# A change to a kernel

A Trainium2 kernel in raw Bass. Each change is traced through the code before it is run; then its result is given, and at the end why.

## The inputs

From the reference program:

~~~python
kernel_name = 'mk_metaformer_d4_conv_nhwc256_r4_afb31f'
~~~

The reference program's inputs, by name, type and shape:

~~~text
x: float32 [16, 16, 16, 64]
L0_conv_w1: float32 [64]
L0_conv_b1: float32 [1]
L0_conv_w2: float32 [64]
L0_conv_b2: float32 [1]
L0_conv_w3: float32 [64]
L0_conv_b3: float32 [1]
L0_ffn_attention_mask: float32 [8, 1, 1, 1024]
L0_ffn_wr: float32 [64, 1]
L0_ffn_br: float32 [1]
L0_ffn_w1: float32 [64, 256]
L0_ffn_b1: float32 [256]
L0_ffn_w2: float32 [256, 64]
L0_ffn_b2: float32 [64]
L1_conv_om_kernel: float32 [3, 3, 64, 27]
L1_conv_om_bias: float32 [27]
L1_conv_kernel: float32 [576, 64]
L1_conv_bias: float32 [64]
L1_ffn_gate_w: float32 [64, 8]
L1_ffn_gate_b: float32 [8]
L1_ffn_W1: float32 [8, 64, 128]
L1_ffn_b1: float32 [8, 128]
L1_ffn_W2: float32 [8, 128, 64]
L1_ffn_b2: float32 [8, 64]
L2_conv_W: float32 [64, 64]
L2_ffn_router_w: float32 [8, 64]
L2_ffn_w1: float32 [8, 64, 64]
L2_ffn_b1: float32 [8, 64]
L2_ffn_w2: float32 [8, 64, 64]
L2_ffn_b2: float32 [8, 64]
L3_conv_w: float32 [64, 64, 3, 3]
L3_conv_b: float32 [64]
L3_conv_u1: complex64 [64, 1, 1, 1]
L3_conv_u2: complex64 [1, 64, 1, 1]
L3_conv_u3: complex64 [1, 1, 3, 1]
L3_ffn_Wr: float32 [64, 8]
L3_ffn_br: float32 [8]
L3_ffn_ln_g: float32 [8, 64]
L3_ffn_ln_b: float32 [8, 64]
L3_ffn_W1: float32 [8, 64, 256]
L3_ffn_b1: float32 [8, 256]
L3_ffn_W2: float32 [8, 256, 64]
L3_ffn_b2: float32 [8, 64]
~~~

## The kernel

This version passes the check below. Parts that the changes do not touch are left out, as marked.

~~~python
from contextlib import ExitStack
import concourse.bass as bass
from concourse import mybir
F32 = mybir.dt.float32
F32R = mybir.dt.float32r
BF16 = mybir.dt.bfloat16
I32 = mybir.dt.int32
ALU = mybir.AluOpType
ACT = mybir.ActivationFunctionType
AX = mybir.AxisListType
P = 128
C = 64
IMG = 16
NT = 4
BLK = NT * P
PIX = IMG * IMG
E = 8
NB = 8
TAPS = 9
KEEP = PIX // 2 - 1
# ... lines 21 to 26 left out
SPLIT0 = {0: 0, 1: 8, 2: 16, 3: 24, 5: 32, 6: 40, 7: 48}
MOE = {3: 8, 5: 4, 7: 16}
CHUNK0 = {1: 0, 3: 16, 5: 80, 7: 112}
MOE0 = {3: 0, 5: 8, 7: 16}
# ... lines 31 to 36 stand in the diff
    if s == 5:
        return [(c,) for c in range(MOE[s])]
    return [(c, c + 1) for c in range(0, MOE[s], 2)]
def weight_of(s, c):
# ... lines 41 to 46 left out
def metaformer(nc, a, out):
    ctx = ExitStack()
    with ctx:
        def sb(name, shape, dt=F32):
            return ctx.enter_context(nc.sbuf_tensor(name, shape, dt))
        def sem(name):
            return ctx.enter_context(nc.semaphore(name))
        banks = ctx.enter_context(nc.psum_tensor("banks", [P, 8, 512], F32))
        bank = [banks[:, i, :] for i in range(8)]
# ... lines 56 to 58 left out
        VT = [sb(f"VT{u}", [C, BLK]) for u in range(2)]
        VS = [sb(f"VS{u}", [P, BLK], F32R) for u in range(2)]
        region = sb("region", [P, 2 * NT * TAPS * C])
        scratch = sb("scratch", [P, 4096])
        def view(t, start, dims):
            size = 1
            for d in dims:
                size *= d
            ap = t[:, start:start + size]
            if len(dims) == 2:
                return ap.rearrange("p (a b) -> p a b", a=dims[0])
            return ap.rearrange("p (a b c) -> p a b c", a=dims[0], b=dims[1])
        VP = [sb(f"VP{u}", [P, 2, IMG + 2, IMG + 2], F32R) for u in range(2)]
        yt = sb("yt", [P, PIX])
# ... lines 73 to 76 left out
        ident = sb("ident", [P, P])
        fold_quads = sb("fold_quads", [2 * QUAD, QUAD])
        identb = sb("identb", [P, P], BF16)
        ones = sb("ones", [P, PIX])
        neghalf = sb("neghalf", [P, NT])
        euler = sb("euler", [P, NT * E])
        prio = sb("prio", [P, NT, E])
        before = sb("before", [P, 2, PIX])
# ... lines 85 to 102 left out
        Ex = view(scratch, 4 * BLK, (NT, PIX))
# ... lines 104 to 108 left out
        junk = sb("junk", [P, PIX])
# ... lines 110 to 112 left out
        wrow = sb("wrow", [P, BLK])
        wcol = sb("wcol", [P, NT])
        above = sb("above", [P, NT])
        tied = sb("tied", [P, NT])
# ... lines 117 to 129 stand in the diff
        hats = sb("hats", [P, 2, NT * TAPS, IMG])
        rest = sb("rest", [P, 2, NT * TAPS, IMG])
        offs = sb("offs", [P, NT, 2 * TAPS])
        HB = [sb(f"HB{u}", [P, NT * TAPS, HAT], BF16) for u in range(2)]
        HT = sb("HT", [HAT, 2, 2, BLK], BF16)
        XR = sb("XR", [P, 3, BLK])
        S = view(scratch, 0, (3, 2, BLK))
# ... lines 137 to 146 stand in the diff
        wgrow = sb("wgrow", [E, C])
        lng = sb("lng", [E, 2, C])
        lngT = sb("lngT", [P, 2, E])
        hid = view(scratch, 0, (4, BLK))
        lg = sb("lg", [P, NT, E])
        ex = sb("ex", [P, NT, E])
        mx = sb("mx", [P, NT])
        sc = sb("sc", [P, NT, E])
        oh1 = sb("oh1", [P, NT, E])
        oh2 = sb("oh2", [P, NT, E])
        l2 = sb("l2", [P, NT, E])
        zz = sb("zz", [P, NT])
        m2 = sb("m2", [P, NT])
        ex2 = sb("ex2", [P, NT])
        cwf = sb("cwf", [P, NT, E])
# ... lines 162 to 168 stand in the diff
        We = sb("We", [P, C])
        VM = [sb(f"VM{u}", [P, PIX]) for u in range(2)]
        ya = sb("ya", [P, PIX])
        ssq = sb("ssq", [P, NT])
        inv2 = [sb(f"inv2{u}", [P, NT]) for u in range(2)]
        relu = [view(region, 2 * BLK * u, (2, BLK)) for u in range(2)]
        sim = [view(region, 2 * BLK * (2 + u), (2, BLK)) for u in range(2)]
        tval = [sb(f"tval{u}", [P, NT, C]) for u in range(2)]
        Ko = sb("Ko", [C, C, TAPS])
        Ki = sb("Ki", [C, TAPS, C])
        Ki_cols = sb("Ki_cols", [P, TAPS, 2, C], F32R)
        c6b = sb("c6b", [P, C])
        ct = sb("ct", [P, BLK])
# ... lines 182 to 207 left out
        w_loaded = sem("w_loaded")
        w2_zeroed = sem("w2_zeroed")
        vec_step = sem("vec_step")
        pool_step = sem("pool_step")
# ... lines 212 to 217 stand in the diff
        v_turned = sem("v_turned")
        vt_ready = sem("vt_ready")
        var2_ready = sem("var2_ready")
        rstd2_ready = sem("rstd2_ready")
# ... lines 222 to 287 left out
        def bcast(ap, n):
            return row(ap).to_broadcast([n, ap.shape[0]])
# ... lines 290 to 296 left out
        loads = [
# ... lines 298 to 302 left out
            (b1[3][:], a["L1_ffn_b1"].rearrange("e h -> h e")),
            (wgrow[:], a["L2_ffn_router_w"]),
            (b1[5][0:C], a["L2_ffn_b1"].rearrange("(n v) h -> v h n", v=2)[0]),
            (b1[5][C:P], a["L2_ffn_b1"].rearrange("(n v) h -> v h n", v=2)[1]),
            (c6b[:], bcast(a["L3_conv_b"], P)),
            (Wg[7][:], a["L3_ffn_Wr"]), (bg[7][:], bcast(a["L3_ffn_br"], P)),
            (lng[:, 0, :], a["L3_ffn_ln_g"]), (lng[:, 1, :], a["L3_ffn_ln_b"]),
            (W2[7][:].rearrange("h (e j) c -> h e j c", j=2), a["L3_ffn_W2"].rearrange("e (j h) c -> h e j c", j=2)),
            (b1[7][:].rearrange("h (e j) -> h e j", j=2), a["L3_ffn_b1"].rearrange("e (j h) -> h e j", j=2)),
# ... lines 312 to 317 left out
        for rows in (slice(0, C), slice(C, P)):
# ... lines 319 to 348 left out
        def _(sp):
# ... lines 350 to 356 left out
            for dst, src in loads:
                sp.dma_start(dst, src).then_inc(w_loaded, 16)
            with sp.Fori(0, NB) as b:
                sp.wait_ge(block_done, b + (7 * NB + 1 + CREDIT))
                sp.dma_start(out_v[:, bass.ds(b * NT, NT), :], X[:, bass.ds(b * NT, NT), :]).then_inc(stored, 16)
            sp.wait_ge(stored, 16 * NB)
        @block.gpsimd
        def _(pool):
            steps = [0]
            def link(ins):
                steps[0] += 1
                ins.then_inc(pool_step, 1)
                pool.wait_ge(pool_step, steps[0])
# ... lines 370 to 408 left out
            pool.nop().then_inc(consts_ready, 1)
# ... lines 410 to 415 left out
            def sum3(out, v):
                part = [v[:, :, j] if len(v.shape) == 3 else v[:, :, :, j] for j in range(3)]
# ... lines 418 to 445 left out
            def seg1(n):
# ... lines 447 to 452 left out
                pool.nop().then_inc(ch_req, 1)
# ... lines 454 to 467 left out
            def seg2(n):
# ... lines 469 to 474 left out
                pool.nop().then_inc(ch_req, 1)
# ... lines 476 to 478 left out
            def inverse(j, norm, scale):
                if scale is None:
                    link(pool.tensor_scalar(factor(11), norm, 1e-12, None, ALU.add))
                else:
                    link(pool.tensor_scalar(factor(11), norm, scale, 1e-12, ALU.mult, ALU.add))
                link(pool.tensor_tensor(factor(j), factor(11), minus1[:], ALU.pow))
            def seg3(n):
# ... lines 486 to 499 left out
                pool.tensor_scalar(Mm[:].rearrange("p r k -> p (r k)"), msum[:, 0:2 * TAPS], factor(10), None, ALU.mult)
                pool.tensor_scalar(vc[:, 0], dc[:, 1, 0], factor(3), None, ALU.mult)
                pool.tensor_scalar(vc[:, 1], dc[:, 1, 1], factor(3), -1.0, ALU.mult, ALU.mult)
                link(pool.tensor_scalar(va[:], au[:], scl[0:C, 9:10], None, ALU.mult))
                pool.nop().then_inc(ch_req, 1)
            def rewind():
                pool.sem_clear(pool_step)
                steps[0] = 0
            pool.wait_ge(first_loaded, 16 * (2 + len(first_loads)))
            link(pool.tensor_scalar(vb[:, 1:2], vb[:, 1:2], -1.0, None, ALU.mult))
            link(pool.tensor_copy(vc[:], ubc[:].rearrange("p h r -> p r h")))
            pool.nop().then_inc(ch_req, 1)
            pool.wait_ge(ch_act, 2)
            link(pool.tensor_copy(Mm[:].rearrange("p r k -> p (r k)"), msum[:, 0:2 * TAPS]))
            rewind()
            def sigma():
# ... lines 516 to 520 left out
                pool.tensor_tensor(invsig[:], factor(0), factor(1), ALU.mult).then_inc(sig_ready, 1)
# ... lines 522 to 536 left out
            def body(i, s, s_next, wrap):
                for u in range(2):
# ... lines 539 to 541 left out
                    if s not in MOE and first_half:
# ... lines 543 to 545 left out
                    if s in MOE and (u == 0 or not wrap):
# ... lines 547 to 551 left out
                    if s in MOE and first_half:
                        seg1(step)
                    if first_half:
                        seg2(step)
                    if s not in (0, 1) and second_half:
                        seg3(step)
                    if second_half:
# ... lines 559 to 564 stand in the diff
                    powers(MOE0[s], s)
# ... lines 566 to 571 stand in the diff
                trips(pool, s, body)
        @block.scalar
        def _(act):
            def copy_turned(dst, ready):
                for h in range(2):
                    ins = act.activation(dst.rearrange("c (m h n) -> c m h n", m=2, h=2)[:, :, h, :],
                                         bank[6][h * C:(h + 1) * C, 0:2 * P].rearrange("c (m n) -> c m n", m=2), ACT.Copy)
# ... lines 579 to 583 left out
            def prep_router(b, s, u):
                act.wait_ge(v_turned, b + (NB * s + 1 + CREDIT))
                if s == 4:
                    act.activation(VM[u][:], bank[6][:, 0:PIX], ACT.Copy).then_inc(vt_ready, 1)
# ... lines 588 to 615 left out
            def gate_stage(i, s, s_next, wrap):
                for u in range(2):
                    b = i * 2 + u
                    act.wait_ge(a_bias, b + 1)
                    for t in range(NT):
                        ins = act.activation(Ex[:, t, :], bank[2 * u][:, (t // 2) * PIX:(t // 2 + 1) * PIX], ACT.Exp,
# ... lines 622 to 630 left out
            def hidden(i, u, s, c, func, bias):
                per = 2 if s == 1 else MOE[s]
# ... lines 633 to 667 left out
            def ht_out(g, slot, taps):
                act.wait_ge(ht_psum, g + 1)
                act.activation(HT[:, slot, 0:taps, :].rearrange("r k n -> r (k n)"),
                               bank[7][0:HAT, 0:taps * BLK // 2].bitcast(BF16), ACT.Copy).then_inc(ht_ready, 1)
# ... lines 672 to 739 left out
            def gelus(i, u, s, unit):
                per = MOE[s]
                for c in unit:
# ... lines 743 to 746 left out
                    act.activation(hid[:, c % 4, :], bank[c % 2][:, :], ACT.Gelu, bias=b1[s][:, w:w + 1]).then_inc(h_ready, 1)
            def cw_out(m):
                act.wait_ge(cw_turned, m + 1)
                act.activation(cwT[:], bank[4][0:2 * E, :], ACT.Copy).then_inc(cwt_ready, 1)
            def wide_out(p, j):
                act.wait_ge(wide_psum, p + 1)
# ... lines 753 to 758 stand in the diff
            def expert_stage(i, s, s_next, wrap):
                units = units_of(s)
                for u in range(2):
                    m = i * 2 + (MOE0[s] + u)
                    p = i * (2 * PAIRS) + (PAIR0[s] + u * PAIRS)
# ... lines 764 to 790 left out
            def attention_stage(i, s, s_next, wrap):
                for u in range(2):
# ... lines 793 to 795 left out
                    act.activation(ya[:], bank[4 + u][:, 0:PIX], ACT.Copy).then_inc(ya_ready, 1)
# ... lines 797 to 814 left out
            for s, stage in enumerate((expert_stage, attention_stage, expert_stage, conv_stage, expert_stage), 3):
                if s in MOE:
# ... lines 817 to 823 left out
        def _(pe):
            pe.sem_inc(v_turned, CREDIT)
            pe.sem_inc(l2_done, 4)
            pe.sem_inc(s_used, 3)
            pe.wait_ge(consts_ready, 2)
            pe.wait_ge(first_loaded, 16 * (2 + len(first_loads)))
# ... lines 830 to 847 stand in the diff
                ins.then_inc(ch_pe, 1)
            def contract(vec):
                m = bank[6][:, 280:280 + 2 * TAPS]
                pe.matmul(m, vec[:, 0:1].to_broadcast([C, P]), U[:, 0:2, :].rearrange("p r k -> p (r k)"),
                          start=True, stop=False)
                pe.matmul(m, vec[:, 1:2].to_broadcast([C, P]), U[:, 1:3, :].rearrange("p r k -> p (r k)"),
# ... lines 854 to 858 left out
            def slot2(n):
# ... lines 860 to 862 left out
                times(lambda k: Ki[:, k, :], vb)
# ... lines 864 to 868 left out
            pe.wait_ge(set_vec, 1)
            pe.wait_ge(ch_req, 1)
            times(lambda k: Ki[:, k, :], vb)
# ... lines 872 to 874 left out
            def turn_v(b, s, u):
# ... lines 876 to 880 left out
                for m in range(2):
                    ins = pe.transpose(bank[6][:, m * P:(m + 1) * P], V[u][:, 2 * m:2 * m + 2, :].rearrange("p t c -> p (t c)"),
                                       ident[:])
                ins.then_inc(v_turned, 1)
            def turn_xn(b, s, u):
                if s == 7:
                    pe.wait_ge(xn_ready, b + 1)
                    pe.wait_ge(vt_ready, b + (NB * s + 1))
                    for m in range(2):
                        ins = pe.transpose(bank[6][:, m * P:(m + 1) * P], XN[:, 2 * m:2 * m + 2, :].rearrange("p t c -> p (t c)"),
                                           ident[:])
# ... lines 892 to 895 left out
            def prep_ahead(part, i, u, s, s_next, wrap):
                if u == 0 and s_next < 8:
                    part(i * 2 + 2 - wrap, s_next, 0)
                elif u == 1 and not wrap:
                    part(i * 2 + 3, s, 1)
            def exact(out, hi, lo, u):
                pe.matmul(out, hi, VS[u][:], start=True, stop=False)
                return pe.matmul(out, lo, VS[u][:], start=False, stop=True)
# ... lines 904 to 927 left out
            def topk_stage(i, s, s_next, wrap):
                for u in range(2):
# ... lines 930 to 933 left out
                    for c in range(2):
                        pe.wait_ge(h_ready, i * 4 + (2 * u + c + 1))
                        exact(bank[c][:, :], W1_hi[1][:, c, :], W1_lo[1][:, c, :], u).then_inc(h_psum, 1)
# ... lines 937 to 951 left out
            def offsets(v):
                om = pair(OFFS_PAIR)[0:2 * QUAD, 0, :]
                for k in range(TAPS):
                    ins = pe.matmul(om, OMK_cols[:, k, :, :].rearrange("p j f -> p (j f)"), window(v, slice(0, 2), k),
# ... lines 956 to 962 left out
            def turn_output(dst):
                for h in range(2):
                    ins = pe.transpose(dst.rearrange("p (m h c) -> p h m c", m=2, h=2)[:, h], yt[:, h * P:(h + 1) * P], ident[:])
                ins.then_inc(y_turned, 1)
            def z_tile(v, t):
                n = TAPS * C // 2
                for h in range(2):
                    for j, kernel in enumerate((KC_hi, KC_lo)):
# ... lines 971 to 984 left out
            def gather(n, k, v):
                pe.wait_ge(s_ready, n + 1 + 3)
                for h in range(2):
                    for m in range(2):
                        ins = pe.matmul(bank[1][m * C:(m + 1) * C, 0:PIX], Z[v][:, 2 * m + h, k * C:(k + 1) * C],
                                        S[:, k % 3, h, m * PIX:(m + 1) * PIX], start=(k == 0 and h == 0),
# ... lines 991 to 996 stand in the diff
                pe.wait_ge(omt_ready, 1)
                turn_offsets()
                pe.wait_ge(emask_ready, 1)
# ... lines 1000 to 1018 left out
            def deform_stage(i, s, s_next, wrap):
                for u in range(2):
# ... lines 1021 to 1115 left out
                    turn_output(bank[1][:, PIX:2 * PIX])
                    if not wrap:
                        turn_offsets()
            def logits(m, s, u):
                for t in range(NT):
                    v = VT[u][:, t * P:(t + 1) * P] if s == 7 else tokens(u, t)
                    ins = pe.matmul(bank[7][:, E * t:E * (t + 1)], v, Wg[s][:], start=True, stop=True)
                ins.then_inc(logits_ready, 1)
            def warm(out, count):
                for _ in range(count):
                    pe.matmul(out, ident[:], before[:].rearrange("p t n -> p (t n)"), start=True, stop=True)
            def first(i, u, s, unit):
                per = MOE[s]
                for c in unit:
# ... lines 1130 to 1132 left out
                    exact(bank[c % 2][:, :], W1_hi[s][:, w, :], W1_lo[s][:, w, :], u % 2).then_inc(h_psum, 1)
            def second(i, u, s, q):
                per, units = MOE[s], units_of(s)
                unit = units[q]
                j = pair_of(s, unit[0])
                p = i * (2 * PAIRS) + (PAIR0[s] + u * PAIRS + j)
# ... lines 1139 to 1149 left out
            def turn_cw(m, p, u):
                pe.wait_ge(cw_ready, m + 1)
                pe.wait_ge(wide_copied, p + 1)
                for t in range(NT):
                    ins = pe.transpose(bank[4][0:2 * E, t * P:(t + 1) * P], cw[u][:, t, :].bitcast(F32), ident[:])
# ... lines 1155 to 1166 left out
                                    start=True, stop=True)
                ins.then_inc(out_psum, 1)
            def expert_start(s):
                if s == 7:
# ... lines 1171 to 1182 stand in the diff
                units = units_of(s)
                for u in range(2):
                    b = i * 2 + u
                    m = b + MOE0[s]
                    p = i * (2 * PAIRS) + (PAIR0[s] + u * PAIRS)
                    more = u == 0 or not wrap
                    for q, unit in enumerate(units):
# ... lines 1190 to 1192 left out
                        if q + 1 < len(units):
                            first(i, u, s, units[q + 1])
# ... lines 1195 to 1212 left out
                    if more:
                        turn_cw(m + 1, p + PAIRS, 1 - u)
                        if s == 7:
                            pe.wait_ge(xt_ready, b + 2)
                        first(i, u + 1, s, units[0])
                    turn_back(b, m, s, u)
            def attention_products(u):
                image = [slice(m * C, (m + 1) * C) for m in range(2)]
                for h in range(2):
                    for m in range(2):
                        ins = pe.matmul(bank[2 * u + m][:, h * PIX:(h + 1) * PIX], VM[u][image[m], h * P:(h + 1) * P],
# ... lines 1224 to 1234 left out
            def attention_stage(i, s, s_next, wrap):
                for u in range(2):
# ... lines 1237 to 1245 left out
                    for j in range(2):
                        for m in range(2):
                            ins = pe.matmul(bank[4 + u][m * C:(m + 1) * C, 0:PIX], tval[u][:, 2 * m + j, :],
                                            sim[u][:, m, j * PIX:(j + 1) * PIX], start=(j == 0), stop=(j == 1),
# ... lines 1250 to 1253 left out
                    for h in range(2):
                        ins = pe.transpose(bank[4 + u][:, PIX + h * P:PIX + (h + 1) * P], ya[:, h * P:(h + 1) * P], ident[:])
                    ins.then_inc(y_ready, 1)
            def convolve(b, u):
                pe.wait_ge(vp_ready, b + (NB + 1))
                pe.wait_ge(yt_ready, b + (NB - 1))
                for k in range(TAPS):
                    ins = pe.matmul(bank[4 + u][:, :], Ki_cols[:, k, :, :].rearrange("p j o -> p (j o)"),
                                    window(u, slice(0, 2), k), start=(k == 0), stop=(k == TAPS - 1))
# ... lines 1263 to 1266 left out
            def conv_stage(i, s, s_next, wrap):
                for u in range(2):
# ... lines 1269 to 1273 left out
                    pe.matmul(bank[2 + u][:, PIX:PIX + 1], ones[0:C, 0:P], ones[0:C, 0:1], start=True, stop=True)
# ... lines 1275 to 1280 left out
            for s, stage in enumerate((gate_stage, topk_stage, deform_stage, expert_stage, attention_stage,
# ... lines 1282 to 1286 left out
                elif s in MOE:
                    expert_start(s)
                elif s == 0:
                    gate_start(s)
                elif s == 4:
                    attention_start(s)
                elif s == 6:
# ... lines 1294 to 1300 stand in the diff
        def _(vec):
            steps = [0]
            def mark(ins):
                steps[0] += 1
                ins.then_inc(vec_step, 1)
            def settle():
                vec.wait_ge(vec_step, steps[0])
            def link(ins):
                mark(ins)
                settle()
            def rewind():
                if steps[0]:
                    settle()
                vec.sem_clear(vec_step)
                steps[0] = 0
# ... lines 1316 to 1322 left out
            for j, k in enumerate((0, 2, 3)):
                w = gcol[:, k:k + 1].to_broadcast([P, P])
                link(vec.tensor_copy(rep_hi[:, j, :], w))
                mark(vec.tensor_tensor(rep_lo[:, j, :], w, rep_hi[:, j, :].bitcast(F32), ALU.subtract))
            mark(vec.tensor_tensor(fold[:], ident[:, 0:C], ident[:, C:P], ALU.add))
            one_of = [ident[0:2 * E, v * E:(v + 1) * E].rearrange("r (e o) -> r e o", o=1).to_broadcast([2 * E, E, C])
                      for v in range(2)]
            mark(vec.tensor_tensor(select[:].rearrange("r j (v c) -> r (j v) c", v=2), one_of[0], one_of[1], ALU.add))
            mark(vec.tensor_tensor(fold_quads[:], ident[0:2 * QUAD, 0:QUAD], ident[0:2 * QUAD, QUAD:2 * QUAD], ALU.add))
# ... lines 1332 to 1337 left out
            mark(vec.tensor_copy(Ki[:, 0:8, :].rearrange("i k o -> i (k o)"), bank[0][0:C, :]))
            mark(vec.tensor_copy(Ki[:, 8, :], bank[1][0:C, 0:C]))
            settle()
            vec.nop().then_inc(set_vec, 1)
# ... lines 1342 to 1377 stand in the diff
                settle()
                for t in range(NT):
                    mark(vec.bn_aggr(moments[:, t, :], stats[:, t, :]))
                settle()
                vec.tensor_scalar(vareps[:], moments[:, :, 1], eps, None, ALU.add).then_inc(ready, 1)
            def prep_stats(b, s):
                if s == 0 and not isinstance(b, int):
                    vec.wait_ge(x_loaded, 16 * (NB - 2))
                stats_of(lambda t: X[:, bass.ds(b * NT + t, 1), :].rearrange("p o c -> p (o c)"), EPS_OF[s], var_ready)
            def prep_norm(b, s, u):
                vec.wait_ge(rstd_ready, b + (NB * s + 1))
                vec.wait_ge(v_turned, b + (NB * s + 1))
                for t in range(NT):
                    place = 2 * (t % 2) + t // 2 if s == 4 else t
                    ins = vec.tensor_scalar(V[u][:, place, :], X[:, bass.ds(b * NT + t, 1), :].rearrange("p o c -> p (o c)"),
                                            moments[:, t, 0:1], rstd[:, t:t + 1], ALU.subtract, ALU.mult)
                ins.then_inc(v_ready, 1)
                if s == 7:
# ... lines 1396 to 1400 left out
                    for t in range(NT):
                        ins = vec.tensor_scalar(XN[:, t, :], V[u][:, t, :], moments[:, t, 0:1], rstd[:, t:t + 1],
                                                ALU.subtract, ALU.mult)
                    ins.then_inc(xn_ready, 1)
            def prep_split(b, s, u):
                if s in SPLIT0:
                    vec.wait_ge(hi_ready, b + (SPLIT0[s] + 1))
                    for h in range(2):
                        part = [VS[u][j * C:(j + 1) * C].rearrange("c (m h n) -> c m h n", m=2, h=2)[:, :, h, :] for j in range(2)]
                        v = bank[6][h * C:(h + 1) * C, 0:2 * P].rearrange("c (m n) -> c m n", m=2)
                        ins = vec.tensor_tensor(part[1], v, part[0].bitcast(F32), ALU.subtract)
                    ins.then_inc(xt_ready if s == 7 else vt_ready, 1)
            def ahead(part, i, u, s, s_next, wrap):
# ... lines 1414 to 1419 left out
                if part is prep_stats:
                    part(b, s2)
                else:
                    part(b, s2, u)
            def xblock(b):
                return X[:, bass.ds(b * NT, NT), :]
            def gate_stage(i, s, s_next, wrap):
                for u in range(2):
                    b = i * 2 + u
                    rows = bank[2 * u][:, :].rearrange("p (m n) -> p m n", m=2)
                    vec.wait_ge(a_rows, b + 1)
                    mark(vec.tensor_reduce(rowmax[:], rows, AX.X, ALU.max))
                    mark(vec.tensor_reduce(rowmin[:], rows, AX.X, ALU.min))
                    mark(vec.tensor_scalar(x1[:], bank[4 + u][:, 0:NT], gbias[:, 1:2], None, ALU.add))
                    settle()
                    mark(vec.tensor_scalar(hi1[:], rowmax[:], gbias[:, 0:1], None, ALU.add))
                    mark(vec.tensor_scalar(lo1[:], rowmin[:], gbias[:, 0:1], None, ALU.add))
                    mark(vec.tensor_scalar(xb1[:], x1[:], gbias[:, 0:1], None, ALU.mult))
                    settle()
                    for m in range(2):
                        mark(vec.tensor_scalar(phi[:, 2 * m:2 * m + 2], x1[:, 2 * m:2 * m + 2], hi1[:, m:m + 1], None, ALU.mult))
                        mark(vec.tensor_scalar(plo[:, 2 * m:2 * m + 2], x1[:, 2 * m:2 * m + 2], lo1[:, m:m + 1], None, ALU.mult))
                    settle()
                    link(vec.tensor_tensor(phi[:], phi[:], plo[:], ALU.max))
                    vec.tensor_tensor(ebias[:], xb1[:], phi[:], ALU.subtract).then_inc(a_bias, 1)
                    ahead(prep_stats, i, u, s, s_next, wrap)
                    vec.wait_ge(a_exp, b + 1)
                    for t in range(NT):
                        m = t // 2
                        mark(vec.scalar_tensor_tensor(junk[:], bank[2 * u + 1][:, m * PIX:(m + 1) * PIX], gbias[:, 2:3],
                                                      Ex[:, t, :], ALU.add, ALU.mult, accum_out=num[:, t:t + 1]))
                        settle()
                    link(vec.reciprocal(den[:], den[:]))
                    vec.tensor_tensor(feats[:], num[:], den[:], ALU.mult).then_inc(a_feat, 1)
# ... lines 1454 to 1456 left out
                    for t in range(NT):
                        xt = X[:, bass.ds(b * NT + t, 1), :].rearrange("p o c -> p (o c)")
                        ins = vec.scalar_tensor_tensor(xt, V[u][:, t, :], gate[:, t:t + 1], xt, ALU.mult, ALU.add)
# ... lines 1460 to 1463 left out
                    rewind()
            def topk_stage(i, s, s_next, wrap):
                for u in range(2):
# ... lines 1467 to 1469 left out
                    for t in range(NT):
                        mark(vec.scalar_tensor_tensor(Ex[:, t, 0:P], wrow[:, t * P:(t + 1) * P], 1.0, ident[:],
                                                      ALU.mult, ALU.mult, accum_out=wcol[:, t:t + 1]))
# ... lines 1473 to 1496 left out
            def hats_distances(b):
# ... lines 1498 to 1504 left out
                vec.nop().then_inc(dist_ready, 1)
                link(vec.tensor_scalar(mask[:], emask[:], 1.0, 0.5, ALU.add, ALU.mult))
                mark(vec.reciprocal(mask[:], mask[:]))
            def hats_masked(b):
# ... lines 1509 to 1513 left out
                vec.nop().then_inc(hat_ready, 1)
            def hats_rest(g, v):
# ... lines 1516 to 1520 left out
                vec.nop().then_inc(hat_ready, 1)
# ... lines 1522 to 1527 left out
            def products(n, k, p):
# ... lines 1529 to 1532 left out
                vec.tensor_tensor(S[:, k % 3], pair(p), xr, ALU.mult).then_inc(s_ready, 1)
            def deform_start(s):
# ... lines 1535 to 1542 left out
                rewind()
            def deform_stage(i, s, s_next, wrap):
                for u in range(2):
# ... lines 1546 to 1576 left out
                    vec.tensor_scalar(yt[:], bank[1][:, 0:PIX], kcb[:], None, ALU.add).then_inc(yt_ready, 1)
                    vec.wait_ge(y_turned, b + 1)
                    vec.tensor_tensor(xblock(b), xblock(b), bank[1][:, PIX:2 * PIX].rearrange("p (t c) -> p t c", t=NT),
                                      ALU.add).then_inc(block_done, 1)
                    rewind()
                    vec.wait_ge(block_done, b + (NB * s + 1 + CREDIT))
            def wide(ap):
                return ap.rearrange("p (t o) -> p t o", o=1).to_broadcast([P, NT, E])
            def choose(m, s):
                vec.wait_ge(logits_ready, m + 1)
                raw = bank[7][:, 0:NT * E].rearrange("p (t e) -> p t e", t=NT)
                if s != 5:
                    link(vec.tensor_tensor(sc[:], raw, bg[s][:].rearrange("p (o e) -> p o e", o=1).to_broadcast([P, NT, E]),
                                           ALU.add))
                    raw = sc[:]
                link(vec.tensor_reduce(mx[:], raw, AX.X, ALU.max))
                link(vec.tensor_tensor(lg[:], raw, wide(mx[:]), ALU.subtract))
                if s == 3:
                    vec.nop().then_inc(lg_ready, 1)
                link(vec.scalar_tensor_tensor(sc[:], lg[:], 0.0, prio[:], ALU.is_equal, ALU.mult))
                link(vec.tensor_reduce(mx[:], sc[:], AX.X, ALU.max))
                link(vec.tensor_tensor(oh1[:], sc[:], wide(mx[:]), ALU.is_equal))
                link(vec.scalar_tensor_tensor(l2[:], oh1[:], -1e30, lg[:], ALU.mult, ALU.add))
                link(vec.tensor_reduce(m2[:], l2[:], AX.X, ALU.max))
                if s != 3:
                    vec.nop().then_inc(lg_ready, 1)
                link(vec.tensor_tensor(oh2[:], l2[:], wide(m2[:]), ALU.is_equal))
                link(vec.tensor_tensor(sc[:], oh2[:], prio[:], ALU.mult))
                link(vec.tensor_reduce(mx[:], sc[:], AX.X, ALU.max))
                link(vec.tensor_tensor(oh2[:], sc[:], wide(mx[:]), ALU.is_equal))
            def weigh(m, s, u):
                vec.wait_ge(ex_ready, m + 1)
                if s == 3:
# ... lines 1610 to 1612 left out
                    link(vec.tensor_tensor(oh1[:], oh1[:], ex[:], ALU.mult))
                else:
                    mark(vec.tensor_scalar(zz[:], ex2[:], 1.0, None, ALU.add))
                    link(vec.tensor_tensor(oh2[:], oh2[:], wide(ex2[:]), ALU.mult))
                    mark(vec.reciprocal(zz[:], zz[:]))
                    link(vec.tensor_tensor(oh1[:], oh1[:], oh2[:], ALU.add))
                link(vec.tensor_tensor(cwf[:], oh1[:], wide(zz[:]), ALU.mult))
                link(vec.tensor_copy(cw[u][:, :, 0:E], cwf[:]))
                vec.tensor_tensor(cw[u][:, :, E:2 * E], cwf[:], cw[u][:, :, 0:E].bitcast(F32), ALU.subtract).then_inc(cw_ready, 1)
            def weight(i, j, s, u):
                per = MOE[s]
                last = max(c for c in range(per) if pair_of(s, c) == j)
                p = i * (2 * PAIRS) + (PAIR0[s] + u * PAIRS + j)
                vec.wait_ge(l2_done, i * (2 * per) + (CHUNK0[s] + u * per + last + 1 + 4))
                vec.wait_ge(wide_copied, p + 2)
                vec.scalar_tensor_tensor(weighted[:] if j else summed[u][:], bank[2 + j % 2][:, :], b2[s][:, j:j + 1],
                                         cwide[:, j, :], ALU.add, ALU.mult).then_inc(pair_used, 1)
                if j:
                    vec.wait_ge(pair_used, p + (PAIR_CREDIT + 1))
                    add = vec.tensor_tensor(summed[u][:], summed[u][:], weighted[:], ALU.add)
                    if j < PAIRS - 1:
                        link(add)
                    else:
# ... lines 1636 to 1645 stand in the diff
                    b = i * 2 + u
                    m = b + MOE0[s]
                    more = u == 0 or not wrap
                    ahead(prep_stats, i, u, s, s_next, wrap)
# ... lines 1650 to 1664 left out
                    rewind()
                    vec.wait_ge(block_done, b + (NB * s + 1 + CREDIT))
            def attention_values(b, u):
                link(vec.tensor_tensor(tmp[:], V[u][:], V[u][:], ALU.mult))
# ... lines 1669 to 1672 left out
                for m in range(2):
                    inv = inv2[u][:].rearrange("p (h m o) -> p h m o", m=2, o=1)[:, :, m].to_broadcast([P, 2, C])
                    ins = vec.tensor_tensor(tval[u][:, 2 * m:2 * m + 2, :],
                                            bank[7 if m == 0 else 6][:, 256:256 + P].rearrange("p (t c) -> p t c", t=2), inv, ALU.mult)
                ins.then_inc(tval_ready, 1)
            def scale_of(u):
                return inv2[u][:].rearrange("p (t o) -> p t o", o=1).to_broadcast([P, NT, C])
            def attention_stage(i, s, s_next, wrap):
                for u in range(2):
# ... lines 1682 to 1687 left out
                    turned = bank[4 + u][:, PIX:2 * PIX].rearrange("p (h m c) -> p h m c", h=2, m=2)
                    link(vec.tensor_tensor(tmp[:].rearrange("p (m h) c -> p h m c", m=2), turned,
                                           inv2[u][:].rearrange("p (h m o) -> p h m o", m=2, o=1).to_broadcast([P, 2, 2, C]), ALU.mult))
                    vec.tensor_tensor(xblock(b), xblock(b), tmp[:], ALU.add).then_inc(block_done, 1)
                    ahead(prep_split, i, u, s, s_next, wrap)
                    rewind()
                    vec.wait_ge(block_done, b + (NB * s + 1 + CREDIT))
            def conv_stage(i, s, s_next, wrap):
                for u in range(2):
# ... lines 1697 to 1700 left out
                    link(vec.tensor_tensor(tmp[:], xblock(b), c6b[:].rearrange("p (o c) -> p o c", o=1).to_broadcast([P, NT, C]),
# ... lines 1702 to 1704 left out
                    vec.scalar_tensor_tensor(xblock(b), bank[2 + u][:, 0:PIX].rearrange("p (t c) -> p t c", t=NT),
                                             invsig[:, 0:1], tmp[:], ALU.mult, ALU.add).then_inc(block_done, 1)
                    ahead(prep_norm, i, u, s, s_next, wrap)
                    ahead(prep_split, i, u, s, s_next, wrap)
                    rewind()
# ... lines 1710 to 1713 left out
            rewind()
            for s, stage in enumerate((gate_stage, topk_stage, deform_stage, expert_stage, attention_stage,
# ... lines 1716 to 1718 left out
                elif s in MOE:
                    expert_start(s)
                else:
                    if s == 1:
                        later_weights()
# ... lines 1724 to 1728 left out
                    rewind()
# ... lines 1730 to 1732 left out
def kernel(**inputs):
# ... lines 1734 to 1739 left out
    for name, value in inputs.items():
# ... lines 1741 to 1752 left out
~~~

## The check

Each version is built for the chip and then run in the instruction-level simulator with its race detector on. The run must end, and the outputs must be finite and agree with the reference within bounds. A version can fail by a data race, a semaphore race, a deadlock, NaN or inf, wrong values, a read of memory that it has not written, or a refusal by the build. The simulator fills memory that was never written with NaN and refuses most reads of bytes that still belong to an earlier tile. The race detector takes semaphore waits and drains, with what follows from them, as order. Queue order serves between TensorE's matmuls and transposes, except in the row-tile case below; on another engine it does not order a compute instruction's write after an earlier compute instruction's read, whatever the distance. It also counts as data races, when nothing orders them, two engines on one PSUM bank and 32-partition quadrant, reads included; two matmuls from different row tiles of one tiling mode into one bank and quadrant; and two Pool instructions in which different Q7 cores both read or both write the same 16 partitions, the cores being counted from each operand's start partition. A wait on an engine's compute instruction covers its earlier compute instructions. Most reads of SBUF or PSUM bytes last written under another tensor's name are refused, padding included.

## Change 1, to the kernel above

~~~diff
--- before.py
+++ after.py
@@ -31,6 +31,8 @@
 PAIRS = E // 2
 PAIR0 = {3: 0, 5: 32, 7: 64}
 STEP0 = {0: 0, 1: 4, 2: 8, 5: 16}
+W1_SLICES = {1: 2, 3: E, 5: E // 2, 7: 2 * E}
+SPLITS = {2: 2, 3: 16, 7: 20}
 CREDIT = 2
 PAIR_CREDIT = 4
 def units_of(s):
@@ -117,13 +119,14 @@
         coef = sb("coef", [P, NT])
         XV = sb("XV", [P, NT, C])
         tmp = sb("tmp", [P, NT, C])
-        OMK = view(scratch, 0, (TAPS, 3 * TAPS))
+        cwide_rows = sb("cwide", [P, PAIRS * BLK])
+        OMK = view(cwide_rows, 1536, (TAPS, 3 * TAPS))
         OMK_cols = sb("OMK_cols", [P, TAPS, 2, QUAD], F32R)
         omb = sb("omb", [2 * QUAD, 1])
         omt = sb("omt", [2 * QUAD, BLK])
-        KC = view(scratch, 256, (TAPS, C))
         KC_hi = sb("KC_hi", [P, TAPS * C], F32R)
         KC_lo = sb("KC_lo", [P, TAPS * C], F32R)
+        KC = sb("KC", [P, TAPS, C])
         kcb = sb("kcb", [P, 1])
         emask = sb("emask", [P, NT, TAPS])
         mask = sb("mask", [P, NT, TAPS])
@@ -137,10 +140,10 @@
         Z = [view(region, u * NT * TAPS * C, (NT, TAPS * C)) for u in range(2)]
         Wg = {3: sb("Wg3", [P, E]), 5: sb("Wg5", [P, E]), 7: sb("Wg7", [C, E])}
         bg = {3: sb("bg3", [P, E]), 7: sb("bg7", [P, E])}
-        W1 = {1: view(region, 0, (2, P)), 3: view(region, 256, (E, P)), 5: view(region, 1280, (E // 2, P)),
-              7: view(region, 1792, (2 * E, P))}
-        W1_hi = {s: sb(f"W1_hi{s}", [P, W1[s].shape[1], P], F32R) for s in W1}
-        W1_lo = {s: sb(f"W1_lo{s}", [P, W1[s].shape[1], P], F32R) for s in W1}
+        W1_hi = {s: sb(f"W1_hi{s}", [P, n, P], F32R) for s, n in W1_SLICES.items()}
+        W1_lo = {s: sb(f"W1_lo{s}", [P, n, P], F32R) for s, n in W1_SLICES.items()}
+        W1 = {1: view(region, 0, (2, P)), 3: view(cwide_rows, 0, (E, P)), 5: view(cwide_rows, 1024, (E // 2, P)),
+              7: sb("W1_7", [P, 2 * E, P])[:]}
         W2 = {3: sb("W2_3", [P, E, C]), 5: sb("W2_5", [P, E // 2, 2 * C]), 7: sb("W2_7", [P, 2 * E, C])}
         b1 = {3: sb("b1_3", [P, E]), 5: sb("b1_5", [P, E // 2]), 7: sb("b1_7", [P, 2 * E])}
         b2 = {3: sb("b2_3", [P, PAIRS]), 5: sb("b2_5", [P, PAIRS]), 7: sb("b2_7", [P, PAIRS])}
@@ -162,7 +165,7 @@
         cw = [sb(f"cw{u}", [P, NT, 2 * E], F32R) for u in range(2)]
         cwT = sb("cwT", [2 * E, BLK], F32R)
         select = sb("select", [2 * E, PAIRS, P], F32R)
-        cwide = sb("cwide", [P, PAIRS, BLK])
+        cwide = cwide_rows[:].rearrange("p (j n) -> p j n", j=PAIRS)
         weighted = sb("weighted", [P, BLK])
         summed = [sb(f"summed{u}", [P, BLK]) for u in range(2)]
         fold = sb("fold", [P, C])
@@ -212,6 +215,7 @@
         consts_ready = sem("consts_ready")
         set_pe = sem("set_pe")
         set_vec = sem("set_vec")
+        split_ready = sem("split_ready")
         var_ready = sem("var_ready")
         rstd_ready = sem("rstd_ready")
         v_ready = sem("v_ready")
@@ -559,6 +563,29 @@
                         if not (s == 5 and wrap):
                             front()
                         rewind()
+                    if u == 0:
+                        split_later(i, s, wrap)
+            def split(hi, raw, lo, first=None):
+                link(pool.tensor_copy(hi, raw))
+                pool.tensor_tensor(lo, raw, (first or hi).bitcast(F32), ALU.subtract).then_inc(split_ready, 1)
+            def split_later(i, s, wrap):
+                if s == 2:
+                    part = bass.ds(i * 2, 2)
+                    split(W1_hi[3][:, part, :], W1[3][:, part, :], W1_lo[3][:, part, :])
+                    part = bass.ds(i, 1)
+                    split(W1_hi[5][:, part, :], W1[5][:, part, :], W1_lo[5][:, part, :])
+                    if not wrap:
+                        part = bass.ds(i * 3, 3)
+                        for rows in (slice(0, C), slice(C, P)):
+                            split(Ki_cols[rows, part, 0, :], Ki[:, part, :], Ki_cols[rows, part, 1, :], Ki_cols[0:C, part, 0, :])
+                if s == 6:
+                    pool.wait_ge(set_vec, 4)
+                    w = W1[7][:, bass.ds(i * 4, 4), :].rearrange("p (e j) h -> p e (j h)", j=2)
+                    g = lngT[:, 0, bass.ds(i * 2, 2)].rearrange("p (e o) -> p e o", o=1).to_broadcast([P, 2, 2 * P])
+                    link(pool.tensor_tensor(w, w, g, ALU.mult))
+                    part = bass.ds(i * 4, 4)
+                    split(W1_hi[7][:, part, :], W1[7][:, part, :], W1_lo[7][:, part, :])
+                rewind()
             prep(0, 0)
             for s in range(8):
                 if s in MOE:
@@ -566,6 +593,11 @@
                 prep(1, s)
                 if s == 0:
                     front()
+                    rewind()
+                if s == 1:
+                    pool.wait_ge(w_loaded, 16 * len(loads))
+                    split(KC_hi[:], KC[:].rearrange("p k f -> p (k f)"), KC_lo[:])
+                    split(OMK_cols[:, :, 0, 0:3 * TAPS], OMK, OMK_cols[:, :, 1, 0:3 * TAPS])
                     rewind()
                 if s == 6:
                     sigma()
@@ -753,6 +785,8 @@
                 act.wait_ge(pair_used, p + 1)
                 act.activation(cwide[:, j, :], bank[4][:, :], ACT.Copy).then_inc(wide_copied, 1)
             def expert_start(s):
+                if s == 7:
+                    act.wait_ge(set_vec, 4)
                 gelus(0, 0, s, units_of(s)[0])
                 cw_out(MOE0[s])
                 prep(1, s, 1)
@@ -830,18 +864,19 @@
             for k in range(TAPS):
                 ins = pe.transpose(bank[k // 8][0:C, (k % 8) * C:(k % 8 + 1) * C], Ko[:, :, k], ident[0:C, 0:C])
             ins.then_inc(set_pe, 1)
-            def later_weights():
-                pe.wait_ge(w_loaded, 16 * len(loads))
-                pe.transpose(bank[2][0:C, 0:E], wgrow[:], ident[0:E, 0:E])
+            def turned_weights():
+                pe.transpose(bank[5][0:C, 0:E], wgrow[:], ident[0:E, 0:E])
                 for j in range(2):
-                    ins = pe.transpose(bank[2][0:C, E * (j + 1):E * (j + 2)], lng[:, j, :], ident[0:E, 0:E])
+                    ins = pe.transpose(bank[5][0:C, E * (j + 1):E * (j + 2)], lng[:, j, :], ident[0:E, 0:E])
                 ins.then_inc(set_pe, 1)
-                pe.wait_ge(set_vec, 2)
+            def last_bias():
+                pe.wait_ge(set_vec, 3)
                 for c in range(MOE[7]):
-                    ins = pe.matmul(bank[3][:, c:c + 1], W1[7][0:C, c, :], lngT[0:C, 1, c // 2:c // 2 + 1],
+                    ins = pe.matmul(bank[5][:, PIX + c:PIX + c + 1], W1[7][0:C, c, :], lngT[0:C, 1, c // 2:c // 2 + 1],
                                     start=True, stop=True)
+                    if c % 4 == 3:
+                        warm(bank[4], 1)
                 ins.then_inc(set_pe, 1)
-                pe.wait_ge(set_vec, 3)
             def times(weights, vec):
                 for k in range(TAPS):
                     ins = pe.matmul(bank[6][0:C, 256 + 2 * k:258 + 2 * k], weights(k), vec[:], start=True, stop=True)
@@ -991,6 +1026,7 @@
                                         stop=(k == TAPS - 1 and h == 1), skip_group_check=True)
                 ins.then_inc(s_used, 1)
             def deform_start(s):
+                pe.wait_ge(split_ready, SPLITS[s])
                 pe.wait_ge(vp_ready, 1)
                 offsets(0)
                 z_tile(0, 0)
@@ -1171,12 +1207,18 @@
                     pe.wait_ge(xt_ready, 1)
                 else:
                     pe.wait_ge(vt_ready, NB * s + 1)
+                if s != 5:
+                    pe.wait_ge(split_ready, SPLITS[s])
                 first(0, 0, s, units_of(s)[0])
                 pe.wait_ge(vt_ready, NB * s + 1)
                 logits(MOE0[s], s, 0)
+                if s == 3:
+                    turned_weights()
                 warm(bank[4], 2)
                 pe.wait_ge(lg_ready, MOE0[s] + 1)
-                warm(bank[4], 6 if s == 3 else 2)
+                if s == 3:
+                    last_bias()
+                warm(bank[4], 2)
                 turn_cw(MOE0[s], PAIR0[s], 0)
                 prep(1, s, 1)
             def expert_stage(i, s, s_next, wrap):
@@ -1294,7 +1336,7 @@
                     conv_start(s)
                 else:
                     if s == 1:
-                        later_weights()
+                        pe.wait_ge(set_vec, 2)
                     prep(1, s, 1)
                 trips(pe, s, stage)
         @block.vector
@@ -1342,36 +1384,19 @@
             rewind()
             def later_weights():
                 vec.wait_ge(w_loaded, 16 * len(loads))
-                for s in (1, 3, 5):
-                    mark(vec.tensor_copy(W1_hi[s][:], W1[s]))
-                for rows in (slice(0, C), slice(C, P)):
-                    mark(vec.tensor_copy(Ki_cols[rows, :, 0, :], Ki[:]))
-                mark(vec.tensor_copy(OMK_cols[:, :, 0, 0:3 * TAPS], OMK))
-                mark(vec.tensor_copy(KC_hi[:], KC.rearrange("p k f -> p (k f)")))
-                settle()
-                for s in (1, 3, 5):
-                    mark(vec.tensor_tensor(W1_lo[s][:], W1[s], W1_hi[s][:].bitcast(F32), ALU.subtract))
-                for rows in (slice(0, C), slice(C, P)):
-                    mark(vec.tensor_tensor(Ki_cols[rows, :, 1, :], Ki[:], Ki_cols[0:C, :, 0, :].bitcast(F32), ALU.subtract))
-                mark(vec.tensor_tensor(OMK_cols[:, :, 1, 0:3 * TAPS], OMK, OMK_cols[:, :, 0, 0:3 * TAPS].bitcast(F32),
-                                       ALU.subtract))
-                mark(vec.tensor_tensor(KC_lo[:], KC.rearrange("p k f -> p (k f)"), KC_hi[:].bitcast(F32), ALU.subtract))
+                link(vec.tensor_copy(W1_hi[1][:], W1[1]))
+                vec.tensor_tensor(W1_lo[1][:], W1[1], W1_hi[1][:].bitcast(F32), ALU.subtract).then_inc(set_vec, 1)
+                rewind()
+            def turned_weights():
                 vec.wait_ge(set_pe, 2)
                 for rows in (slice(0, C), slice(C, P)):
-                    mark(vec.tensor_copy(Wg[5][rows], bank[2][0:C, 0:E]))
-                    mark(vec.tensor_copy(lngT[rows], bank[2][0:C, E:3 * E].rearrange("c (j e) -> c j e", j=2)))
+                    mark(vec.tensor_copy(Wg[5][rows], bank[5][0:C, 0:E]))
+                    mark(vec.tensor_copy(lngT[rows], bank[5][0:C, E:3 * E].rearrange("c (j e) -> c j e", j=2)))
                 settle()
                 vec.nop().then_inc(set_vec, 1)
+            def last_bias():
                 vec.wait_ge(set_pe, 3)
-                mark(vec.tensor_tensor(b1[7][:], b1[7][:], bank[3][:, 0:MOE[7]], ALU.add))
-                for e in range(E):
-                    w = W1[7][:, 2 * e:2 * e + 2, :]
-                    mark(vec.tensor_scalar(w, w, lngT[:, 0, e:e + 1], None, ALU.mult))
-                settle()
-                link(vec.tensor_copy(W1_hi[7][:], W1[7]))
-                link(vec.tensor_tensor(W1_lo[7][:], W1[7], W1_hi[7][:].bitcast(F32), ALU.subtract))
-                vec.nop().then_inc(set_vec, 1)
-                rewind()
+                vec.tensor_tensor(b1[7][:], b1[7][:], bank[5][:, PIX:PIX + MOE[7]], ALU.add).then_inc(set_vec, 1)
             def stats_of(src, eps, ready):
                 for t in range(NT):
                     mark(vec.bn_stats(stats[:, t, :], src(t)))
@@ -1636,10 +1661,14 @@
                         add.then_inc(sum_ready, 1)
             def expert_start(s):
                 choose(MOE0[s], s)
+                if s == 3:
+                    turned_weights()
                 prep_stats(1, s)
                 weigh(MOE0[s], s, 0)
                 prep_norm(1, s, 1)
                 prep_split(1, s, 1)
+                if s == 3:
+                    last_bias()
                 rewind()
             def expert_stage(i, s, s_next, wrap):
                 for u in range(2):
~~~

### Trace

1. Hunks in order.
 - Constants: `W1_SLICES`, and `SPLITS` 2, 16, 20.
 - Buffers: `cwide_rows` (2048 fp32 columns) holds raw `W1[3]`, `W1[5]` and `OMK`; `KC` and `W1_7` become tensors of their own; `cwide` becomes a view.
 - Semaphore `split_ready`.
 - Pool: `split` and `split_later` in stages 2 and 6, plus two splits before stage 1.
 - ACT: waits `set_vec` 4 before stage 7.
 - PE: `later_weights` becomes `turned_weights` and `last_bias` on bank 5 in stage 3; waits on `split_ready`; stage 1 waits `set_vec` 2.
 - Vector: keeps only the `W1[1]` split early; the turned copies and the `b1[7]` sum move to stage 3.

2. Layout of `cwide_rows`. `W1[3]` takes 0–1023, `W1[5]` 1024–1535, `OMK` 1536–1778; 2048 is the end. All are views of one tensor, so no name changes. The additions are 2304 + 8192 bytes per partition; the total cannot be formed from the printed allocations.

3. Counts of `split_ready`. Before stage 1: KC and OMK, 2. Stage 2 has four pairs of blocks: i = 0, 1, 2 give 2 + 2 each and the wrap trip gives 2, so 14 more, 16 in all. Stage 6 gives 4, so 20. Slices: `W1[3]` 2×4 = 8, `W1[5]` 4, `Ki_cols` 3×3 = 9 taps, `W1[7]` 4×4 = 16. These equal `SPLITS` and the slice counts.

4. Could ACT overwrite raw weights in `cwide` while Pool still reads them? `wide_out` writes after `wide_psum`, which PE raises in stage 3, behind `pe.wait_ge(split_ready, SPLITS[s])` with 16. Each increment sits on the subtraction, the last reader of the raw slice. That order holds. Stage 5 skips the wait, but 16 was already seen in stage 3 and covers `W1_hi[5]` and the `Ki_cols` used in stage 6.

5. Weights loaded in time? PE no longer waits `w_loaded` itself. In stage 1 it waits `set_vec` 2, raised by Vector after `vec.wait_ge(w_loaded, 16 * len(loads))`; that covers `wgrow`, `lng` and `W1[7]`. Pool has its own wait before its first raw read. `Ki` reaches Pool through `set_vec` 1, PE's `times`, and `pool.wait_ge(ch_act, 2)`; the ACT link between is left out.

6. Stage 3 handshake. PE issues `logits`, then `turned_weights` (set_pe 2), then waits `lg_ready`, then `set_vec` 3. Vector runs `choose`, then waits `set_pe` 2, copies, settles and raises `set_vec` 3. PE's bias matmuls raise `set_pe` 3; Vector reads them at the end of its `expert_start` and raises 4. Between these, `weigh` needs `lg_ready` (through Pool), and `prep_split` needs PE's `prep(1, s, 1)`, which follows `turn_cw` and so `cw_ready`. No cycle appears.

7. Bank 5. Stage 2's Vector reads of pairs precede `yt_ready`, which PE needs for its last `turn_output`. `last_bias` writes columns 256–271 only after `set_vec` 3, so the turned columns have been read. The next writer of bank 5 in stage 3 is not printed; no conflict is shown.

8. `W1[7]` is scaled in place by Pool in stage 6. PE's unscaled read ended before `set_pe` 3, hence before `set_vec` 4, for which Pool waits. The scaling is linked before the copy, and the copy before the subtraction. ACT's wait covers `b1[7]`.

9. Pool's step counter. `split_later` ends with `rewind()`, now also after u = 0. Every `pool_step` increment comes from `link`, which waits at once, so clearing never meets an outstanding increment, and the Python count returns to 0 with it.

10. The subtraction in `split` carries only `split_ready`, and Pool never waits on that semaphore. Which Pool instructions may then run beside it? For the 128-partition splits the follower has operands starting at partition 0, so each core keeps its own partitions.

11. The exception is `for rows in (slice(0, C), slice(C, P))`. In the second pass the output `Ki_cols[rows, part, 1, :]` starts at partition 64, while inputs `Ki` and `Ki_cols[0:C, part, 0, :]` start at 0. The inputs share a quadrant. Counting cores from each operand's start, cores 0–3 write partitions 64–127. In an ordinary 128-partition instruction cores 4–7 write those.

12. What precedes that pass? The `hi` copy for rows 64–127 writes with cores 0–3. The only unfinished predecessor is the subtraction for rows 0–63, writing 0–63 with the same cores; the earlier `W1_lo[5]` subtraction was covered by the `link` of the first pass. Nothing conflicts there.

13. What follows it? For i = 0, 1, 2 the subtraction of rows 64–127 is the last engine instruction of `split_later`. Then comes `rewind()`: `pool.sem_clear(pool_step)`, with no wait. The body goes on with u = 1. The first engine instruction there can be ordered behind the subtraction only by a signal raised at or after it; the only such signal is `split_ready`, waited for by PE in stage 3 alone. Waits on `ch_act` or the variance answer requests made before it or by other engines.

14. Does the follower span partitions 64–127? Several segment openings are left out. Printed Pool work includes `Mm` and the `factor` columns, and `neghalf` is declared `[P, NT]`, which indicate full height; the printed `va` and `vb` work is 64 high. A full-height write there uses cores 4–7 on partitions 64–127, while cores 0–3 may still be writing them. The Trainium skill's GPSIMD page states that consecutive Pool instructions are not a barrier between Q7 cores: a core starts instruction N+1 once its own share of N is done. The check counts two cores both writing the same 16 partitions as a data race. If it required the same bytes, this place would be clean.

15. Weighing. Counts, layout, PSUM handoff and semaphore chains close. The place left open is the unwaited `Ki_cols` subtraction starting at partition 64, followed by u = 1 Pool work in the first trip of stage 2. By the wording of the check this would be a data race. The doubt lies in the unprinted first follower and in whether byte overlap is needed. The forecast is a data race.

Verdict before the run: it fails with a data race (chance of passing: 42 in 100).

### Result

The version deadlocked.

~~~text
DeadlockException: Deadlock detected!
simulate(): machine quiescent with 11 timeline(s) still parked — deadlock:
  Core 0: PL waits for an instruction of its own.
  The program has branches, so an instruction said to be still to come may never run.
  Core 0: PL is stuck at I-1729 (RegisterAlu, just before kernel.py:569): pool_step (Sem105) is 1 and must be >= 13. PL I-1713 (TensorTensor, kernel.py:585) adds 1 on each pass of its loop, and PL is stuck in that loop at I-1729; 3 more instructions would add to it.
  Core 0: DVE is stuck at I-8868 (EventSemaphore, just before kernel.py:1417): rstd_ready (Sem111) is 53 and must be >= 54. PL I-1711 (TensorTensor, kernel.py:530) adds 1 on each pass of its loop, and PL is stuck in that loop at I-1729; 5 more instructions would add to it.
  Core 0: ACT is stuck at I-2899 (Activation, kernel.py:609): v_turned (Sem113) is 55 and must be >= 56. PE I-5605 (Matmult, kernel.py:917) adds 1 on each pass of its loop, and PE is stuck in that loop at I-5630; 5 more instructions would add to it.
  Core 0: PE is stuck at I-5630 (Matmult, kernel.py:917): v_ready (Sem112) is 53 and must be >= 54. D
~~~

## Trying a fix

PL is parked in the `split` copy after the scaling link of `split_later`: `pool_step` is 1 and must be at least 13, so Python counted 12 links before this one. The DVE line places the stall: `rstd_ready` 53 of 54 is block 5 of stage 6, thus trip i = 1, u = 0. The likely source of the 12 is `sigma()`, called before `trips` with no `rewind()` printed after it. In trip 0 the semaphore also holds 12. The added `rewind()` in `split_later` then clears it, but the loop body keeps its built-in 13, and the next trip's link gives only 1. The added stage 6 links set this off. The loop must start with both counts at 0; clearing after `sigma()` supplies that once. The message is cut after PE.

~~~diff
--- before.py
+++ after.py
@@ -602,4 +602,5 @@
                 if s == 6:
                     sigma()
+                    rewind()
                 trips(pool, s, body)
         @block.scalar
~~~

With both counts at 0 on entry, the three waited steps of each stage 6 trip see matching values, and the closing `rewind()` restores 0. Every printed `pool_step` increment is waited for before the clear; `sigma`'s last instruction uses only `sig_ready`. The remaining risk is a fault that the deadlock hid: stage 7 has not yet run. A pass is somewhat more likely than not. Chance of passing: 72 in 100.

The patched version passed the check.

The patched version passed, and the one added `rewind()` is the only difference, so it cures the deadlock and the later stages ran through; it was not run on a chip. It runs once before stage 6's trips, adds no wait and takes back no part of the change. Two details told before the run need mending. A stage 6 trip has two counted steps, the links of the scaling and of the `split` copy, not three. PL was parked at the wait of the scaling link, before the copy. That the 12 counted steps are `sigma`'s rests on left-out lines; the run shows only that the clear was missing there.

## Why change 1 failed

The deciding rule is in the printed `link` and `rewind()`: a wait's value is fixed from `steps[0]` when the body is traced, while `sem_clear` acts at run time on each trip. A traced loop with counted waits therefore needs the Python count and the semaphore to agree on entry to every trip. The earlier kernel also left the count standing before stage 6; likely no clear or link ran in that stage's Pool loop, so the standing count did no harm.

A chip would hang too, since no instruction can meet the wait; the Trainium skill's page on debugging hangs names unsatisfiable semaphore waits as a cause.

The trace in hindsight. Step 9 fell short: "the Python count returns to 0 with it" is true where the body ends, but the step checked only that place. It never compared the count at loop entry with the count after one pass.

The printed code pointed there: `sigma()` stands directly before `trips(pool, s, body)` without `rewind()`, while the neighbouring `front()` and the new `split` calls each have one. `split_later` is given `i` for `bass.ds(i * 4, 4)`, which suggests that one traced body serves several trips. So step 15 was false where it said that the "semaphore chains close".

Step 13 was also wrong that `split_ready` is waited for "by PE in stage 3 alone": `expert_start` waits for it before stage 7 too, and `deform_start` waits for the earlier count 2. Neither wait orders the `u = 1` work behind the subtraction.

The race of steps 10 to 15 was not reported. The failing run went through stage 2 without reporting it, and the patched version passed with the same `Ki_cols` splits. Whether the unprinted follower could conflict on a chip is not settled by that.

To carry over. When a change adds a semaphore clear or a counted wait inside a loop whose body is traced once, compare the Python count and the semaphore at loop entry with both after one pass, including steps counted just before the loop.
